# A change to a kernel

A Trainium2 kernel in Tile. Each change is traced through the code before it is run; then its result is given, and at the end why.

## The inputs

From the reference program:

~~~python
kernel_name = 'mk_adaln_d1_jaxref_r8_531f03'
~~~

The reference program's inputs, by name, type and shape:

~~~text
L0_attn_x: float32 [8, 512, 128]
L0_attn_ln1_g: float32 [128]
L0_attn_ln1_b: float32 [128]
L0_attn_ln2_g: float32 [128]
L0_attn_ln2_b: float32 [128]
L0_attn_att_time_mix: float32 [1, 1, 128]
L0_attn_att_combined_mix: float32 [1, 1, 128]
L0_attn_time_decay: float32 [128]
L0_attn_time_first: float32 [128]
L0_attn_Wk: float32 [128, 128]
L0_attn_Wv: float32 [128, 128]
L0_attn_Wr: float32 [128, 128]
L0_attn_Wo: float32 [128, 128]
L0_attn_ffn_time_mix: float32 [1, 1, 128]
L0_attn_ffn_combined_mix: float32 [1, 1, 128]
L0_attn_Fk: float32 [512, 128]
L0_attn_Fv: float32 [128, 512]
L0_attn_Fr: float32 [128, 128]
L0_ffn_w_router: float32 [16, 128]
L0_ffn_gate_up_proj: float32 [16, 128, 512]
L0_ffn_down_proj: float32 [16, 256, 128]
L0_ffn_w_gate: float32 [256, 128]
L0_ffn_w_up: float32 [256, 128]
L0_ffn_w_down: float32 [128, 256]
L0_c: float32 [8, 128]
L0_wmod: float32 [128, 768]
~~~

## The kernel

This version passes the check below.

~~~python
from contextlib import ExitStack
import concourse.bass as bass
import concourse.tile as tile
from concourse import mybir
from concourse._compat import with_exitstack
from concourse.ap import dram_disjoint_views
from concourse.masks import make_identity, make_upper_triangular
F32 = mybir.dt.float32
I32 = mybir.dt.int32
AF = mybir.ActivationFunctionType
ALU = mybir.AluOpType
AX = mybir.AxisListType
P = 128
NB, T, C = 8, 512, 128
NCH = T // P
NJ = NB * NCH
NE, FF = 16, 256
NBLK = NJ + NE - 1
NSLOT = NBLK * P
NTOK = NB * T
CW = C + 1
EPS = 1e-5
K_CLAMP = 60.0
GATE_MIN = 0.25
STAGGER = 3
_COLS = ["tm", "cm", "ftm", "fcm", "td", "tf", "g1", "b1", "g2", "b2"]
_ATT = [("Wk", 128), ("Wv", 128), ("Wr", 128), ("Wo", 128)]
_FFN = [("Fk", 512), ("Fr", 128), ("Fv", 512), ("router", 16)]
_SHARED = [("wg", 256), ("wu", 256), ("wd", 256)]
def _offsets(parts):
    out, at = {}, 0
    for name, n in parts:
        out[name] = (at, at + n)
        at += n
    return out, at
@with_exitstack
def kernel_body(
    ctx: ExitStack,
    tc: tile.TileContext,
    x: bass.AP,
    mod_in: bass.AP,
    cols_in: bass.AP,
    w_att: bass.AP,
    w_ffn: bass.AP,
    w_shared: bass.AP,
    w_exp: bass.AP,
    out: bass.AP,
):
    nc = tc.nc
    xbuf = nc.dram_tensor("sorted_in", [NSLOT, CW], F32, kind="Internal").ap()
    xviews = dram_disjoint_views(xbuf, NJ)
    ybuf = nc.dram_tensor("routed_out", [NTOK + NSLOT, C], F32, kind="Internal").ap()
    yviews = dram_disjoint_views(ybuf, NBLK)
    dpool = ctx.enter_context(tc.tile_pool(name="dram", bufs=1, space=bass.MemoryType.DRAM))
    modbuf = dpool.tile([NB, 6 * C], F32, name="modbuf")
    const = ctx.enter_context(tc.tile_pool(name="const", bufs=1))
    ps = ctx.enter_context(tc.tile_pool(name="ps", bufs=8, space=bass.MemoryType.PSUM))
    def bank(name):
        return ps.tile([P, 512], F32, tag="ps", name=name)
    mod_sb = const.tile([P, NB + 6 * C], F32, name="mod_sb")
    nc.sync.dma_start(out=mod_sb, in_=mod_in)
    x_all = const.tile([P, NJ, C], F32, name="x_all")
    xv = x.rearrange("b (c p) d -> b p c d", p=P)
    nc.scalar.dma_start(out=x_all[:, 0:NCH, :], in_=xv[0])
    cols = const.tile([P, len(_COLS)], F32, name="cols")
    nc.scalar.dma_start(out=cols, in_=cols_in)
    att_at, att_n = _offsets(_ATT)
    ffn_at, ffn_n = _offsets(_FFN)
    sh_at, sh_n = _offsets(_SHARED)
    att_sb = const.tile([P, att_n], F32, name="att_sb")
    nc.scalar.dma_start(out=att_sb, in_=w_att)
    nc.scalar.dma_start(out=x_all[:, NCH : 2 * NCH, :], in_=xv[1])
    ffn_sb = const.tile([P, ffn_n], F32, name="ffn_sb")
    nc.scalar.dma_start(out=ffn_sb, in_=w_ffn)
    sh_sb = const.tile([P, sh_n], F32, name="sh_sb")
    def att(name):
        return att_sb[:, att_at[name][0] : att_at[name][1]]
    def ffn(name):
        return ffn_sb[:, ffn_at[name][0] : ffn_at[name][1]]
    def shared(name):
        return sh_sb[:, sh_at[name][0] : sh_at[name][1]]
    def col(name):
        i = _COLS.index(name)
        return cols[:, i : i + 1]
    ident = const.tile([P, P], F32, name="ident")
    make_identity(nc, ident)
    tri = const.tile([P, P], F32, name="tri")
    make_upper_triangular(nc, tri, 1.0, diag=False)
    ones = const.tile([P, P], F32, name="ones")
    nc.gpsimd.memset(ones, 1.0)
    nhalf = const.tile([P, NCH], F32, name="nhalf")
    nc.gpsimd.memset(nhalf, -0.5)
    revidx = const.tile([P, NE], F32, name="revidx")
    nc.gpsimd.iota(revidx, [[-1, NE]], base=NE, channel_multiplier=0, allow_small_or_imprecise_dtypes=True)
    kidx = const.tile([P, NJ], F32, name="kidx")
    nc.gpsimd.iota(kidx, [[P, NJ]], base=0, channel_multiplier=0, allow_small_or_imprecise_dtypes=True)
    bidx = const.tile([P, NBLK], F32, name="bidx")
    nc.gpsimd.iota(bidx, [[1, NBLK]], base=0, channel_multiplier=0, allow_small_or_imprecise_dtypes=True)
    keep = const.tile([P, NE, NJ], F32, name="keep")
    nc.gpsimd.memset(keep, 1.0)
    nc.gpsimd.memset(keep[:, :, 0:1], 0.0)
    silu_c = const.tile([P, NB], F32, name="silu_c")
    nc.scalar.activation(silu_c, mod_sb[:, 0:NB], AF.Silu)
    mod8 = const.tile([NB, 6, C], F32, name="mod8")
    mod8f = mod8.rearrange("p a c -> p (a c)")
    for lo in range(0, 6 * C, 384):
        pm = bank(f"pm_{lo}")
        nc.tensor.matmul(pm[:NB, :384], lhsT=silu_c, rhs=mod_sb[:, NB + lo : NB + lo + 384], start=True, stop=True)
        nc.vector.tensor_copy(mod8f[:, lo : lo + 384], pm[:NB, :384])
    def gated(v, shape, name):
        sgn = const.tile(shape, F32, name=f"sgn_{name}")
        nc.vector.tensor_scalar(sgn, v, 0.0, 2.0, ALU.is_ge, ALU.mult)
        nc.vector.tensor_scalar_add(sgn, sgn, -1.0)
        mag = const.tile(shape, F32, name=f"mag_{name}")
        nc.vector.scalar_tensor_tensor(mag, v, -1.0, v, ALU.mult, ALU.max)
        nc.vector.scalar_tensor_tensor(v, mag, GATE_MIN, sgn, ALU.max, ALU.mult)
    for a in (1, 4):
        nc.vector.tensor_scalar_add(mod8[:, a, :], mod8[:, a, :], 1.0)
    gated(mod8[:, 5, :], [NB, C], "gb")
    nc.sync.dma_start(out=modbuf, in_=mod8f)
    mod_all = const.tile([P, NB, 6 * C], F32, name="mod_all")
    for b in range(NB):
        nc.sync.dma_start(out=mod_all[:, b, :], in_=modbuf[b].partition_broadcast(P))
        if b + 2 < NB:
            nc.sync.dma_start(out=x_all[:, (b + 2) * NCH : (b + 3) * NCH, :], in_=xv[b + 2])
    nc.sync.dma_start(out=sh_sb, in_=w_shared)
    def mod_of(b, a):
        return mod_all[:, b, a * C : (a + 1) * C].unsqueeze(1).to_broadcast([P, NCH, C])
    mod_cols = const.tile([P, 3, NB], F32, name="mod_cols")
    pmt = bank("pmt")
    for i in range(3):
        lo = NB + (2 + i) * C
        nc.tensor.matmul(pmt[:, i * NB : (i + 1) * NB], lhsT=mod_sb[:, lo : lo + C], rhs=silu_c, start=True, stop=True)
    nc.vector.tensor_copy(mod_cols, pmt[:, : 3 * NB].rearrange("p (a b) -> p a b", a=3))
    gated(mod_cols[:, 0, :], [P, NB], "ga")
    nc.vector.tensor_scalar_add(mod_cols[:, 2, :], mod_cols[:, 2, :], 1.0)
    zero = const.tile([P, NSLOT * CW // P // 3], F32, name="zero")
    nc.gpsimd.memset(zero, 0.0)
    xbuf_flat = xbuf.rearrange("(p k) c -> p (k c)", p=P)
    nz = NSLOT * CW // P // 3
    for i in range(3):
        nc.sync.dma_start(out=xbuf_flat[:, i * nz : (i + 1) * nz], in_=zero)
    half = C // 2
    coef = const.tile([P, 4], F32, name="coef")
    for i, (tm, cm) in enumerate((("tm", "cm"), ("ftm", "fcm"))):
        prev = coef[:, i : i + 1]
        nc.vector.tensor_scalar(prev, col(tm), -1.0, 1.0, ALU.mult, ALU.add)
        nc.vector.tensor_add(coef[0:half, i : i + 1], coef[0:half, i : i + 1], col(cm)[0:half])
    eu = coef[:, 2:3]
    ed = coef[:, 3:4]
    nc.scalar.activation(ed, col("td"), AF.Exp)
    nc.scalar.activation(ed, ed, AF.Exp, scale=-1.0)
    nc.scalar.activation(eu, col("tf"), AF.Exp)
    ed_bc = const.tile([P, T], F32, name="ed_bc")
    nc.vector.tensor_copy(ed_bc, ed.to_broadcast([P, T]))
    states = []
    for i in range(2):
        sa_ = const.tile([P, T + 1], F32, name=f"state_a{i}")
        sb_ = const.tile([P, T + 1], F32, name=f"state_b{i}")
        nc.gpsimd.memset(sa_[:, 0:1], 0.0)
        nc.gpsimd.memset(sb_[:, 0:1], 0.0)
        states.append((sa_, sb_))
    h2T = const.tile([P, NB, T], F32, name="h2T")
    xs_all = const.tile([P, NJ, CW], F32, name="xs_all")
    nc.gpsimd.iota(xs_all[:, :, C], [[P, NJ]], base=1, channel_multiplier=1, allow_small_or_imprecise_dtypes=True)
    spare = const.tile([P, NBLK], F32, name="spare")
    nc.gpsimd.iota(spare, [[P, NBLK]], base=NTOK + 1, channel_multiplier=1, allow_small_or_imprecise_dtypes=True)
    onehot = const.tile([P, NE, NJ], F32, name="onehot")
    first_ctx = ctx.enter_context(ExitStack())
    wk = first_ctx.enter_context(tc.tile_pool(name="wk", bufs=2))
    sm = first_ctx.enter_context(tc.tile_pool(name="sm", bufs=4))
    def tok(name, tag, bufs=None):
        return wk.tile([P, NCH, C], F32, tag=tag, name=name, bufs=bufs)
    def chan(name, tag, bufs=None):
        return wk.tile([P, T], F32, tag=tag, name=name, bufs=bufs)
    def moments(src, name):
        stats = sm.tile([P, NCH, 6], F32, tag="stats", name=f"st_{name}")
        mv = sm.tile([P, NCH, 2], F32, tag="mv", name=f"mv_{name}")
        for c in range(NCH):
            nc.vector.bn_stats(stats[:, c, :], src[:, c, :])
            nc.vector.bn_aggr(mv[:, c, :], stats[:, c, :])
        rstd = sm.tile([P, NCH], F32, tag="rstd", name=f"rstd_{name}")
        nc.gpsimd.tensor_scalar(rstd, mv[:, :, 1], EPS, 1.0, ALU.add, ALU.mult)
        nc.gpsimd.tensor_tensor(rstd, rstd, nhalf, ALU.pow)
        return mv, rstd
    def normed(src, mv, rstd, name):
        dst = tok(f"n_{name}", "normed", 4)
        for c in range(NCH):
            nc.vector.tensor_scalar(
                dst[:, c, :], src[:, c, :], mv[:, c, 0:1], rstd[:, c : c + 1], ALU.subtract, ALU.mult
            )
        return dst
    def transposed(src, name):
        pt = bank(f"pt_{name}")
        for c in range(NCH):
            nc.tensor.transpose(pt[:, c * P : (c + 1) * P], src[:, c, :], ident)
        return pt
    def mixed(xT, tm, prev, cm, name):
        xm = chan(f"xm_{name}", "xm", 3)
        nc.scalar.activation(xm, xT, AF.Copy, scale=tm)
        nc.vector.scalar_tensor_tensor(xm[:, 1:T], xT[:, 0 : T - 1], prev, xm[:, 1:T], ALU.mult, ALU.add)
        nc.vector.scalar_tensor_tensor(
            xm[half:P, 0 : T - 1], xT[half:P, 1:T], cm[half:P], xm[half:P, 0 : T - 1], ALU.mult, ALU.add
        )
        return xm
    def product(ws, rhss, name):
        pp = bank(f"pp_{name}")
        for i, (w, rhs) in enumerate(zip(ws, rhss)):
            nc.tensor.matmul(pp, lhsT=w, rhs=rhs, start=(i == 0), stop=(i == len(ws) - 1))
        return pp
    last = {}
    def by_token(srcs, ws, name):
        pp = bank(f"pb_{name}")
        for c in range(NCH):
            for i, (s, w) in enumerate(zip(srcs, ws)):
                last["pe"] = nc.tensor.matmul(
                    pp[:, c * P : (c + 1) * P], lhsT=s[:, c * P : (c + 1) * P], rhs=w,
                    start=(i == 0), stop=(i == len(ws) - 1),
                )
        return pp.rearrange("p (c d) -> p c d", c=NCH)
    def batch(b):
        js = slice(b * NCH, (b + 1) * NCH)
        xb = x_all[:, js, :]
        mom = moments(xb, f"h{b}")
        yield
        h = normed(xb, *mom, f"h{b}")
        nc.gpsimd.tensor_mul(h, h, mod_of(b, 1))
        nc.gpsimd.tensor_add(h, h, mod_of(b, 0))
        yield
        mom = moments(h, f"x1{b}")
        yield
        x1n = normed(h, *mom, f"x1{b}")
        pt = transposed(x1n, f"a{b}")
        x1T = chan(f"x1T{b}", "x1T", 3)
        nc.scalar.activation(x1T, pt, AF.Identity, bias=col("b1"), scale=col("g1"))
        yield
        xm = mixed(x1T, col("tm"), coef[:, 0:1], col("cm"), f"a{b}")
        yield
        pk = product([att("Wk")], [xm], f"k{b}")
        pv = product([att("Wv")], [xm], f"v{b}")
        pr = product([att("Wr")], [xm], f"r{b}")
        k = chan(f"k{b}", "k")
        nc.vector.tensor_scalar_min(k, pk, K_CLAMP)
        r = chan(f"r{b}", "r")
        nc.scalar.activation(r, pr, AF.Sigmoid)
        nc.scalar.activation(k, k, AF.Exp)
        yield
        kv = chan(f"kv{b}", "kv")
        nc.vector.tensor_mul(kv, k, pv)
        sa_, sb_ = states[b % 2]
        nc.vector.tensor_tensor_scan(sb_[:, 1 : T + 1], ed_bc, k, 0.0, ALU.mult, ALU.add)
        nc.vector.tensor_tensor_scan(sa_[:, 1 : T + 1], ed_bc, kv, 0.0, ALU.mult, ALU.add)
        yield
        den = chan(f"den{b}", "den")
        nc.vector.scalar_tensor_tensor(den, k, eu, sb_[:, 0:T], ALU.mult, ALU.add)
        nc.vector.reciprocal(den, den)
        num = chan(f"num{b}", "num")
        nc.vector.scalar_tensor_tensor(num, kv, eu, sa_[:, 0:T], ALU.mult, ALU.add)
        nc.vector.tensor_mul(num, num, den)
        nc.gpsimd.tensor_mul(num, num, r)
        yield
        x2 = by_token([x1T, num], [ident, att("Wo")], f"o{b}")
        yield
        mom = moments(x2, f"x3{b}")
        yield
        x3n = normed(x2, *mom, f"x3{b}")
        pt = transposed(x3n, f"c{b}")
        x3T = chan(f"x3T{b}", "x3T", 3)
        nc.scalar.activation(x3T, pt, AF.Identity, bias=col("b2"), scale=col("g2"))
        yield
        xm2 = mixed(x3T, col("ftm"), coef[:, 1:2], col("fcm"), f"c{b}")
        yield
        kk = wk.tile([P, NCH, T], F32, tag="kk", name=f"kk{b}")
        for i in range(NCH):
            pf = product([ffn("Fk")[:, i * P : (i + 1) * P]], [xm2], f"f{b}_{i}")
            nc.scalar.activation(kk[:, i, :], pf, AF.Relu)
            if i % 2:
                nc.scalar.activation(kk[:, i, :], kk[:, i, :], AF.Square)
            else:
                nc.vector.tensor_mul(kk[:, i, :], kk[:, i, :], pf)
            if i == 1:
                yield
        yield
        pr2 = product([ffn("Fr")], [xm2], f"r2{b}")
        r2 = chan(f"r2{b}", "r2")
        nc.scalar.activation(r2, pr2, AF.Sigmoid)
        pkv = product(
            [ffn("Fv")[:, i * P : (i + 1) * P] for i in range(NCH)], [kk[:, i, :] for i in range(NCH)], f"kv{b}"
        )
        ga = mod_cols[:, 0, b : b + 1]
        nc.scalar.activation(x3T, x3T, AF.Copy, scale=ga)
        yield
        nc.vector.scalar_tensor_tensor(r2, pkv, ga, r2, ALU.mult, ALU.mult)
        nc.vector.tensor_add(r2, r2, x3T)
        pt = transposed(r2.rearrange("p (c d) -> p c d", c=NCH), f"x5{b}")
        yield
        nc.vector.tensor_add(xb, xb, pt.rearrange("p (c d) -> p c d", c=NCH))
        mom = moments(xb, f"h2{b}")
        yield
        h2 = normed(xb, *mom, f"h2{b}")
        pt = transposed(h2, f"h2{b}")
        nc.scalar.activation(
            h2T[:, b, :], pt, AF.Identity, bias=mod_cols[:, 1, b : b + 1], scale=mod_cols[:, 2, b : b + 1]
        )
        nc.gpsimd.tensor_mul(h2, h2, mod_of(b, 4))
        nc.gpsimd.tensor_add(h2, h2, mod_of(b, 3))
        yield
        pl = bank(f"pl{b}")
        for c in range(NCH):
            nc.tensor.matmul(
                pl[:, c * NE : (c + 1) * NE], lhsT=h2T[:, b, c * P : (c + 1) * P], rhs=ffn("router"),
                start=True, stop=True,
            )
        yield
        logits = sm.tile([P, NCH, NE], F32, tag="logits", name=f"lg{b}")
        nc.vector.tensor_copy(logits, pl[:, : NCH * NE].rearrange("p (c e) -> p c e", c=NCH))
        best = sm.tile([P, NCH], F32, tag="best", name=f"best{b}")
        nc.vector.tensor_reduce(best, logits, AX.X, ALU.max)
        score = sm.tile([P, NCH], F32, tag="score", name=f"score{b}")
        nc.scalar.activation(score, best, AF.Sigmoid)
        for c in range(NCH):
            nc.scalar.activation(xs_all[:, b * NCH + c, 0:C], h2[:, c, :], AF.Copy, scale=score[:, c : c + 1])
        rev = revidx.unsqueeze(1).to_broadcast([P, NCH, NE])
        nc.vector.tensor_tensor(logits, logits, best.unsqueeze(2).to_broadcast([P, NCH, NE]), ALU.is_equal)
        nc.vector.tensor_mul(logits, logits, rev)
        first = sm.tile([P, NCH], F32, tag="first", name=f"first{b}")
        nc.vector.tensor_reduce(first, logits, AX.X, ALU.max)
        nc.vector.tensor_tensor(
            onehot[:, :, js].rearrange("p e c -> p c e"), rev,
            first.unsqueeze(2).to_broadcast([P, NCH, NE]), ALU.is_equal,
        )
    waiting, running, step = [batch(b) for b in range(NB)], [], 0
    while waiting or running:
        if waiting and step % STAGGER == 0:
            running.append(waiting.pop(0))
        step += 1
        for g in list(running):
            if next(g, running) is running:
                running.remove(g)
    first_ctx.close()
    wk = ctx.enter_context(tc.tile_pool(name="wk2", bufs=2, reuse_waits="tile"))
    oh_flat = onehot.rearrange("p e j -> p (e j)")
    pre = bank("pre")
    nc.tensor.matmul(pre, lhsT=tri, rhs=oh_flat, start=True, stop=True)
    tot = bank("tot")
    nc.tensor.matmul(tot, lhsT=ones, rhs=oh_flat, start=True, stop=True)
    cum = const.tile([P, NE, NJ], F32, name="cum")
    cum_flat = cum.rearrange("p e j -> p (e j)")
    nc.vector.tensor_tensor_scan(cum_flat, keep.rearrange("p e j -> p (e j)"), tot, 0.0, ALU.mult, ALU.add)
    big = const.tile([P, NBLK, NE], F32, name="big")
    nblk = const.tile([P, NE], F32, name="nblk")
    over = big.rearrange("p k e -> p (k e)")[:, : NE * NJ].rearrange("p (e j) -> p e j", e=NE)
    nc.vector.tensor_tensor(
        over, cum[:, :, NJ - 1 : NJ].to_broadcast([P, NE, NJ]), kidx.unsqueeze(1).to_broadcast([P, NE, NJ]), ALU.is_gt
    )
    nc.vector.tensor_reduce(nblk, over, AX.X, ALU.add)
    ends = const.tile([P, NE], F32, name="ends")
    nc.vector.tensor_tensor_scan(ends, ones[:, :NE], nblk, 0.0, ALU.mult, ALU.add)
    begin = const.tile([P, NE], F32, name="begin")
    nc.vector.tensor_sub(begin, ends, nblk)
    nc.vector.tensor_scalar_mul(begin, begin, float(P))
    past = const.tile([P, NBLK], F32, name="past")
    nc.vector.tensor_tensor(
        big, bidx.unsqueeze(2).to_broadcast([P, NBLK, NE]), ends.unsqueeze(1).to_broadcast([P, NBLK, NE]), ALU.is_ge
    )
    nc.vector.tensor_reduce(past, big, AX.X, ALU.add)
    wrow = const.tile([P, NBLK], I32, name="wrow")
    nc.vector.tensor_scalar(wrow, past, float(NE - 1), float(P), ALU.min, ALU.mult)
    nc.vector.tensor_sub(cum_flat, cum_flat, tot)
    nc.vector.tensor_add(cum_flat, cum_flat, pre)
    nc.vector.tensor_add(cum, cum, begin.unsqueeze(2).to_broadcast([P, NE, NJ]))
    nc.vector.tensor_mul(cum, cum, onehot)
    slot_f = const.tile([P, NJ], F32, name="slot_f")
    nc.vector.tensor_reduce(slot_f, cum.rearrange("p e j -> p j e"), AX.X, ALU.add)
    slot = const.tile([P, NJ], I32, name="slot")
    nc.vector.tensor_copy(slot, slot_f)
    for j in range(NJ):
        nc.gpsimd.indirect_dma_start(
            out=xviews[j],
            out_offset=bass.IndirectOffsetOnAxis(ap=slot[:, j : j + 1], axis=0),
            in_=xs_all[:, j, :],
            in_offset=None,
            bounds_check=NSLOT - 1,
        )
    for b in range(NB):
        js = slice(b * NCH, (b + 1) * NCH)
        acts = []
        for i in range(2):
            fs = slice(i * P, (i + 1) * P)
            pg = product([shared("wg")[:, fs]], [h2T[:, b, :]], f"sg{b}_{i}")
            pu = product([shared("wu")[:, fs]], [h2T[:, b, :]], f"su{b}_{i}")
            act = chan(f"sact{b}_{i}", f"sact{i}")
            last["act"] = nc.scalar.activation(act, pg, AF.Silu)
            nc.vector.tensor_mul(act, act, pu)
            acts.append(act)
        psh = by_token(acts, [shared("wd")[:, i * P : (i + 1) * P] for i in range(2)], f"sh{b}")
        sh = tok(f"sh{b}", "sh")
        nc.vector.tensor_mul(sh, psh, mod_of(b, 5))
        last["dve"] = nc.vector.tensor_add(x_all[:, js, :], x_all[:, js, :], sh)
    exp_pool = ctx.enter_context(tc.tile_pool(name="exp", bufs=2, reuse_waits="tile"))
    LOADS, PACK, AHEAD = 8, 4, 4
    ws, acts, places = {}, {}, {}
    xs_in = xT = py = None
    def load_weights(k):
        w = ws[k] = exp_pool.tile([P, 2 * FF + 2 * C], F32, tag="w", name=f"w{k}", bufs=AHEAD + 2)
        at = nc.sync.value_load(wrow[0:1, k : k + 1], min_val=0, max_val=(NE - 1) * P)
        nc.sync.dma_start(out=w, in_=w_exp[bass.ds(at, P), :])
    def rows_in(k):
        nonlocal xs_in
        n = min(LOADS, NBLK - k)
        xs_in = exp_pool.tile([P, LOADS, CW], F32, tag="xs_in", name=f"xs_in{k}")
        nc.sync.dma_start(
            out=xs_in[:, :n, :], in_=xbuf[k * P : (k + n) * P, :].rearrange("(k p) c -> p k c", p=P)
        )
        to = exp_pool.tile([P, LOADS], F32, tag="to", name=f"to{k}")
        nc.vector.tensor_scalar(to[:, :n], xs_in[:, :n, C], 0.0, None, ALU.is_equal)
        nc.vector.tensor_mul(to[:, :n], to[:, :n], spare[:, k : k + n])
        nc.vector.tensor_add(to[:, :n], to[:, :n], xs_in[:, :n, C])
        place = exp_pool.tile([P, LOADS], I32, tag="place", name=f"place{k}")
        nc.vector.tensor_scalar_add(place[:, :n], to[:, :n], -1.0)
        for i in range(n):
            places[k + i] = place[:, i : i + 1]
    def first_half(k):
        nonlocal xT
        if k % LOADS == 0:
            rows_in(k)
        q = k % PACK
        if q == 0:
            n = min(PACK, NBLK - k)
            px = bank(f"px{k}")
            for i in range(n):
                nc.tensor.transpose(px[:, i * P : (i + 1) * P], xs_in[:, k % LOADS + i, 0:C], ident)
            xT = exp_pool.tile([P, PACK * P], F32, tag="xT", name=f"xT{k}")
            nc.scalar.copy(xT[:, : n * P], px[:, : n * P])
        pg = bank(f"pg{k}")
        for i in range(4):
            nc.tensor.matmul(
                pg[:, i * P : (i + 1) * P], lhsT=ws[k][:, i * P : (i + 1) * P], rhs=xT[:, q * P : (q + 1) * P],
                start=True, stop=True,
            )
        act = acts[k] = exp_pool.tile([P, FF], F32, tag="act", name=f"act{k}", bufs=3)
        nc.scalar.activation(act, pg[:, :FF], AF.Silu)
        nc.vector.tensor_mul(act, act, pg[:, FF:])
    def second_half(k):
        nonlocal py
        q = k % PACK
        if q == 0:
            py = bank(f"py{k}")
        for i in range(2):
            nc.tensor.matmul(
                py[:, q * P : (q + 1) * P], lhsT=acts[k][:, i * P : (i + 1) * P],
                rhs=ws[k][:, 2 * FF + i * C : 2 * FF + (i + 1) * C], start=(i == 0), stop=(i == 1),
            )
        if q == PACK - 1 or k == NBLK - 1:
            n, k0 = q + 1, k - q
            yt = exp_pool.tile([P, PACK, C], F32, tag="yt", name=f"yt{k0}")
            nc.vector.tensor_copy(yt[:, :n, :], py[:, : n * P].rearrange("p (k d) -> p k d", d=C))
            for i in range(n):
                nc.gpsimd.indirect_dma_start(
                    out=yviews[k0 + i],
                    out_offset=bass.IndirectOffsetOnAxis(ap=places[k0 + i], axis=0),
                    in_=yt[:, i, :],
                    in_offset=None,
                    bounds_check=NTOK + NSLOT - 1,
                )
    for k in range(AHEAD):
        load_weights(k)
    with tc.issue_after(last["pe"].ins), tc.issue_after(last["dve"].ins), tc.issue_after(last["act"].ins):
        for k in range(NBLK + 1):
            if k + AHEAD < NBLK:
                load_weights(k + AHEAD)
            if k < NBLK:
                first_half(k)
            if k:
                second_half(k - 1)
    for b in range(NB):
        js = slice(b * NCH, (b + 1) * NCH)
        y = tok(f"y{b}", "y", NB)
        nc.sync.dma_start(out=y, in_=ybuf[b * T : (b + 1) * T, :].rearrange("(c p) d -> p c d", p=P))
        (nc.gpsimd if b % 2 else nc.vector).tensor_mul(y, y, mod_of(b, 5))
        nc.vector.tensor_add(y, y, x_all[:, js, :])
        nc.scalar.dma_start(out=out[b].rearrange("(c p) d -> p c d", p=P), in_=y)
def _lay_out(i):
    import numpy as np
    a = {k: np.asarray(v) for k, v in i.items()}
    L, M = "L0_attn_", "L0_ffn_"
    def chunks(w):
        return w.reshape(-1, P, w.shape[1]).transpose(1, 0, 2).reshape(P, -1)
    def joined(*xs):
        return np.ascontiguousarray(np.concatenate(xs, axis=1))
    gate_up = a[M + "gate_up_proj"].reshape(NE * P, 2 * FF)
    down = a[M + "down_proj"].reshape(NE, 2, P, C).transpose(0, 2, 1, 3).reshape(NE * P, 2 * C)
    return {
        "x": np.ascontiguousarray(a[L + "x"]),
        "mod_in": joined(a["L0_c"].T, a["L0_wmod"]),
        "cols_in": np.stack(
            [
                a[L + n].reshape(-1)
                for n in (
                    "att_time_mix", "att_combined_mix", "ffn_time_mix", "ffn_combined_mix", "time_decay", "time_first",
                    "ln1_g", "ln1_b", "ln2_g", "ln2_b",
                )
            ],
            axis=1,
        ),
        "w_att": joined(*(a[L + n].T for n in ("Wk", "Wv", "Wr", "Wo"))),
        "w_ffn": joined(a[L + "Fk"].T, a[L + "Fr"].T, chunks(a[L + "Fv"].T), a[M + "w_router"].T),
        "w_shared": joined(a[M + "w_gate"].T, a[M + "w_up"].T, chunks(a[M + "w_down"].T)),
        "w_exp": joined(gate_up, down),
    }
def kernel(**inputs):
    import concourse.bacc as bacc
    from concourse.bass_utils import run_bass_kernel_spmd
    nc = bacc.Bacc("TRN2", target_bir_lowering=False, num_devices=1)
    arrays, args = {}, []
    for name, arr in _lay_out(inputs).items():
        arrays[f"in_{name}"] = arr
        args.append(nc.dram_tensor(f"in_{name}", arr.shape, mybir.dt.from_np(arr.dtype), kind="ExternalInput").ap())
    args.append(nc.dram_tensor("out_dram", (NB, T, C), F32, kind="ExternalOutput").ap())
    with tile.TileContext(nc) as tc:
        kernel_body(tc, *args)
    r = run_bass_kernel_spmd(nc, [arrays], core_ids=[0])
    return r.results[0]["out_dram"]
~~~

## The check

Each version is built for the chip and then run in the instruction-level simulator with its race detector on. The run must end, and the outputs must be finite and agree with the reference within bounds. A version can fail by a data race, a semaphore race, a deadlock, NaN or inf, wrong values, a read of memory that it has not written, or a refusal by the build. The simulator fills memory that was never written with NaN and refuses most reads of bytes that still belong to an earlier tile. Tile gives a tile its slot at its first write; tiles of one tag take their slots in the order in which the code first writes them, while other ready work may be reordered; a deadlock over slots is found when the kernel is built.

## Change 1, to the kernel above

~~~diff
--- before.py
+++ after.py
@@ -1,3 +1,4 @@
+import math
 from contextlib import ExitStack
 import concourse.bass as bass
 import concourse.tile as tile
@@ -21,6 +22,7 @@
 CW = C + 1
 EPS = 1e-5
 K_CLAMP = 60.0
+E_CLAMP = math.exp(K_CLAMP)
 GATE_MIN = 0.25
 STAGGER = 3
 _COLS = ["tm", "cm", "ftm", "fcm", "td", "tf", "g1", "b1", "g2", "b2"]
@@ -100,7 +102,9 @@
     nc.gpsimd.memset(keep, 1.0)
     nc.gpsimd.memset(keep[:, :, 0:1], 0.0)
     silu_c = const.tile([P, NB], F32, name="silu_c")
-    nc.scalar.activation(silu_c, mod_sb[:, 0:NB], AF.Silu)
+    nc.scalar.activation(silu_c, mod_sb[:, 0:NB], AF.Tanh, scale=0.5)
+    nc.vector.tensor_scalar(silu_c, silu_c, 0.5, 0.5, ALU.mult, ALU.add)
+    nc.vector.tensor_mul(silu_c, silu_c, mod_sb[:, 0:NB])
     mod8 = const.tile([NB, 6, C], F32, name="mod8")
     mod8f = mod8.rearrange("p a c -> p (a c)")
     for lo in range(0, 6 * C, 384):
@@ -134,6 +138,9 @@
     nc.vector.tensor_copy(mod_cols, pmt[:, : 3 * NB].rearrange("p (a b) -> p a b", a=3))
     gated(mod_cols[:, 0, :], [P, NB], "ga")
     nc.vector.tensor_scalar_add(mod_cols[:, 2, :], mod_cols[:, 2, :], 1.0)
+    ga_half = const.tile([P, NB], F32, name="ga_half")
+    nc.vector.tensor_scalar_mul(ga_half, mod_cols[:, 0, :], 0.5)
+    nc.vector.tensor_scalar_mul(att("Wo"), att("Wo"), 0.5)
     zero = const.tile([P, NSLOT * CW // P // 3], F32, name="zero")
     nc.gpsimd.memset(zero, 0.0)
     xbuf_flat = xbuf.rearrange("(p k) c -> p (k c)", p=P)
@@ -182,12 +189,15 @@
         rstd = sm.tile([P, NCH], F32, tag="rstd", name=f"rstd_{name}")
         nc.gpsimd.tensor_scalar(rstd, mv[:, :, 1], EPS, 1.0, ALU.add, ALU.mult)
         nc.gpsimd.tensor_tensor(rstd, rstd, nhalf, ALU.pow)
-        return mv, rstd
-    def normed(src, mv, rstd, name):
+        shift = sm.tile([P, NCH], F32, tag="shift", name=f"shift_{name}")
+        nc.gpsimd.tensor_scalar(shift, mv[:, :, 0], -1.0, 0.0, ALU.mult, ALU.add)
+        nc.gpsimd.tensor_mul(shift, shift, rstd)
+        return shift, rstd
+    def normed(src, shift, rstd, name):
         dst = tok(f"n_{name}", "normed", 4)
         for c in range(NCH):
-            nc.vector.tensor_scalar(
-                dst[:, c, :], src[:, c, :], mv[:, c, 0:1], rstd[:, c : c + 1], ALU.subtract, ALU.mult
+            nc.scalar.activation(
+                dst[:, c, :], src[:, c, :], AF.Identity, bias=shift[:, c : c + 1], scale=rstd[:, c : c + 1]
             )
         return dst
     def transposed(src, name):
@@ -224,8 +234,8 @@
         mom = moments(xb, f"h{b}")
         yield
         h = normed(xb, *mom, f"h{b}")
-        nc.gpsimd.tensor_mul(h, h, mod_of(b, 1))
-        nc.gpsimd.tensor_add(h, h, mod_of(b, 0))
+        nc.vector.tensor_mul(h, h, mod_of(b, 1))
+        nc.vector.tensor_add(h, h, mod_of(b, 0))
         yield
         mom = moments(h, f"x1{b}")
         yield
@@ -240,10 +250,10 @@
         pv = product([att("Wv")], [xm], f"v{b}")
         pr = product([att("Wr")], [xm], f"r{b}")
         k = chan(f"k{b}", "k")
-        nc.vector.tensor_scalar_min(k, pk, K_CLAMP)
+        nc.scalar.activation(k, pk, AF.Exp)
         r = chan(f"r{b}", "r")
-        nc.scalar.activation(r, pr, AF.Sigmoid)
-        nc.scalar.activation(k, k, AF.Exp)
+        nc.scalar.activation(r, pr, AF.Tanh, scale=0.5)
+        nc.vector.tensor_scalar_min(k, k, E_CLAMP)
         yield
         kv = chan(f"kv{b}", "kv")
         nc.vector.tensor_mul(kv, k, pv)
@@ -257,7 +267,7 @@
         num = chan(f"num{b}", "num")
         nc.vector.scalar_tensor_tensor(num, kv, eu, sa_[:, 0:T], ALU.mult, ALU.add)
         nc.vector.tensor_mul(num, num, den)
-        nc.gpsimd.tensor_mul(num, num, r)
+        nc.vector.scalar_tensor_tensor(num, r, 1.0, num, ALU.add, ALU.mult)
         yield
         x2 = by_token([x1T, num], [ident, att("Wo")], f"o{b}")
         yield
@@ -274,24 +284,21 @@
         for i in range(NCH):
             pf = product([ffn("Fk")[:, i * P : (i + 1) * P]], [xm2], f"f{b}_{i}")
             nc.scalar.activation(kk[:, i, :], pf, AF.Relu)
-            if i % 2:
-                nc.scalar.activation(kk[:, i, :], kk[:, i, :], AF.Square)
-            else:
-                nc.vector.tensor_mul(kk[:, i, :], kk[:, i, :], pf)
+            nc.scalar.activation(kk[:, i, :], kk[:, i, :], AF.Square)
             if i == 1:
                 yield
         yield
         pr2 = product([ffn("Fr")], [xm2], f"r2{b}")
         r2 = chan(f"r2{b}", "r2")
-        nc.scalar.activation(r2, pr2, AF.Sigmoid)
+        nc.scalar.activation(r2, pr2, AF.Tanh, scale=0.5)
         pkv = product(
             [ffn("Fv")[:, i * P : (i + 1) * P] for i in range(NCH)], [kk[:, i, :] for i in range(NCH)], f"kv{b}"
         )
         ga = mod_cols[:, 0, b : b + 1]
         nc.scalar.activation(x3T, x3T, AF.Copy, scale=ga)
         yield
-        nc.vector.scalar_tensor_tensor(r2, pkv, ga, r2, ALU.mult, ALU.mult)
-        nc.vector.tensor_add(r2, r2, x3T)
+        nc.vector.scalar_tensor_tensor(r2, r2, 1.0, pkv, ALU.add, ALU.mult)
+        nc.vector.scalar_tensor_tensor(r2, r2, ga_half[:, b : b + 1], x3T, ALU.mult, ALU.add)
         pt = transposed(r2.rearrange("p (c d) -> p c d", c=NCH), f"x5{b}")
         yield
         nc.vector.tensor_add(xb, xb, pt.rearrange("p (c d) -> p c d", c=NCH))
@@ -302,8 +309,6 @@
         nc.scalar.activation(
             h2T[:, b, :], pt, AF.Identity, bias=mod_cols[:, 1, b : b + 1], scale=mod_cols[:, 2, b : b + 1]
         )
-        nc.gpsimd.tensor_mul(h2, h2, mod_of(b, 4))
-        nc.gpsimd.tensor_add(h2, h2, mod_of(b, 3))
         yield
         pl = bank(f"pl{b}")
         for c in range(NCH):
@@ -317,9 +322,13 @@
         best = sm.tile([P, NCH], F32, tag="best", name=f"best{b}")
         nc.vector.tensor_reduce(best, logits, AX.X, ALU.max)
         score = sm.tile([P, NCH], F32, tag="score", name=f"score{b}")
-        nc.scalar.activation(score, best, AF.Sigmoid)
+        nc.scalar.activation(score, best, AF.Tanh, scale=0.5)
+        nc.vector.tensor_scalar(score, score, 0.5, 0.5, ALU.mult, ALU.add)
+        ph = transposed(h2T[:, b, :].rearrange("p (c d) -> p c d", c=NCH), f"xs{b}")
         for c in range(NCH):
-            nc.scalar.activation(xs_all[:, b * NCH + c, 0:C], h2[:, c, :], AF.Copy, scale=score[:, c : c + 1])
+            nc.scalar.activation(
+                xs_all[:, b * NCH + c, 0:C], ph[:, c * P : (c + 1) * P], AF.Copy, scale=score[:, c : c + 1]
+            )
         rev = revidx.unsqueeze(1).to_broadcast([P, NCH, NE])
         nc.vector.tensor_tensor(logits, logits, best.unsqueeze(2).to_broadcast([P, NCH, NE]), ALU.is_equal)
         nc.vector.tensor_mul(logits, logits, rev)
~~~

### Trace

1. The hunks in order.
 - `import math` and `E_CLAMP = math.exp(K_CLAMP)` add a Python constant.
 - `silu_c` [128,8] is built from Tanh plus two VectorE ops.
 - `ga_half` [128,8] is a new const tile, and `att("Wo")` is halved in place.
 - `moments` makes a new `shift` tile (pool `sm`, 4 slots, [128,4]) and returns it instead of `mv`; `normed` moves to ScalarE.
 - The `h` modulation moves from GpSimd to VectorE.
 - `k` is exponentiated before the clamp, and `r` becomes tanh.
 - `num` is multiplied by `r + 1`.
 - The `kk` square always runs on ScalarE.
 - `r2` becomes tanh, and its combination is rewritten with `ga_half`.
 - The `h2` modulation is removed.
 - `score` comes from tanh, a new PSUM tile `ph` (tag `ps`) holds transposes of `h2T`, and `xs_all` is written from `ph`.

2. `silu_c`. With t = tanh(x/2), `0.5*t + 0.5` is sigmoid(x), and the last multiply by `mod_sb[:, 0:NB]` gives x·sigmoid(x). All three writes go to the same tile before the first matmul that names it. Tile orders ACT to DVE to PE through the tile accesses, and the operands are fp32 SBUF [128,8]. The value is silu.

3. Does halving `Wo` reach another reader, or come before the load? `att_sb` is filled by `nc.scalar.dma_start(out=att_sb, in_=w_att)` earlier in the code, so the in-place VectorE op is a tracked read after that write. Only `by_token([x1T, num], [ident, att("Wo")], ...)` reads columns 384:512, once per batch, and the halving runs once outside `batch`. `num` carries (tanh(x/2)+1) = 2·sigmoid(x). The factor 2·0.5 is 1, and the `ident` term is untouched.

4. `ga_half` is taken after `gated(mod_cols[:, 0, :], ...)`, so it is half the gated value. Old result: `pkv*ga*sig + x3T*ga`. New: `r2 = (t+1)*pkv = 2*sig*pkv`, then `r2*ga_half + x3T`, where `x3T` was already scaled by `ga`. Equal. The first op has one PSUM tensor, `pkv`. The Trainium skill's PSUM page allows VectorE at most one PSUM tensor input, so this is legal. The second op has none in PSUM.

5. `normed`. `shift = (mean * -1 + 0) * rstd`, and Identity computes `rstd*x + shift = (x-mean)*rstd`. Each `bias` and `scale` is a [128,1] fp32 slice. The sources are `xb` (SBUF), `h` (SBUF), `x2` (PSUM) and `xb`. ScalarE may read PSUM, and GpSimd touches only `mv`, `shift`, `rstd` and `nhalf` in SBUF. Both `shift` and `rstd` are fully written for columns 0..3 before `normed` reads them. `x2` is also read by `bn_stats` on VectorE, but the ScalarE read needs the statistics through `mv`, `rstd` and `shift`, and Tile adds same-bank ordering.

6. Can the four `shift` slots deadlock? Numbering phases by yields, moments occur at phases 0, 2, 9, 16 and their `normed` at 1, 3, 10, 17. With `STAGGER = 3` the phases present in one step share a residue mod 3.
 - Residue 0 step: phase 9 allocates, phase 3 consumes the tile made at phase 2, phase 0 allocates. Peak 3.
 - Residue 1 step: phase 16 allocates, then phases 10 and 1 consume the two left over. Peak 3.
 - Residue 2 step: phase 17 consumes one, then phase 2 allocates. Peak 1.
 The first batch gives fewer, and the last ones drain. Three of four slots are the most held. `mv` is now released sooner, at the GpSimd read.

7. The `normed` tag has 4 slots. Formerly `h2` stayed from phase 17 to 19; now its last reader is the transpose in phase 17. `h` spans phases 1 to 3, and `x1n`, `x3n` end in their own phase. Demand drops.

8. Can the eighth PSUM slot run out with `ph`? `ph` is first written in phase 19, which shares its step with phases 16, 13, 10, 7, 4, 1, and the oldest batch is written first. Tiles carried into that step are `pl` (phase 18), the `x5` transpose (phase 15, read at 16) and `x2` (phase 8, read at 9 and 10). The copy into `logits` releases `pl` before `ph`. So three carried banks plus `ph` is four of eight, and the readers of `ph` stand directly after it. No later tile has to be written first.

9. Is `ph` the right data? `h2T[:, b, :]` is channels by 512 tokens. Rearranged to [128,4,128], slice c is tokens 128c..128c+127, and the transpose lands token-major in `pt[:, c*P:(c+1)*P]`. Four times 128 fp32 is 2 KiB, one bank. `h2T` holds `n*mod_cols[:,2] + mod_cols[:,1]`. `mod_cols` rows come from `(2+i)*C`, so i=1 is chunk 3 and i=2 is chunk 4 with 1 added. The deleted lines used `mod_of(b, 4)` (also plus 1) and `mod_of(b, 3)`. Same quantity. Only columns 0:128 of `xs_all` are written, and column 128 keeps its iota.

10. `score` is scaled to 0.5t+0.5 before the four Copy activations read it. `best` is still used unchanged in `is_equal`. Routing uses logits from the same matmul, with only rounding-level changes in `normed`.

11. Does Exp before the clamp bring inf? Exp overflows fp32 above about 88. Below that, min(exp(k), e^60) equals exp(min(k,60)), and e^60 ≈ 1.14e26 is finite. `pk` is a product of a mixed layer norm and `Wk`; passing 88 would need very large weights, and the input draw is not printed. Even inf would be clamped to a finite value before `kv`. Exp reads `pk` from PSUM and writes SBUF, legal.

12. `kk`: Relu then Square on ScalarE, equal to relu(x)·x. The `h` modulation on VectorE uses the same SBUF operands in the same order before `moments(h)`. Space grows by one 32-byte const and a few 16-byte slots against 208 KiB; const, `wk` and `sm` total about 192 KB, over 15 KiB below.

13. Forecast: the algebra of each half-factor cancels, each new tile has its writer ahead, and slot counts hold. The riskiest new access is the `ph` PSUM tile late in the pipeline; the preceding `nc.vector.tensor_copy(logits, ...)`, which frees `pl`, and the immediate Copy reads close it. The remaining doubt is a routing tie flipped by rounding. A pass is expected.

Verdict before the run: it passes the check (chance of passing: 90 in 100).

### Result

The version produced NaN or inf.

~~~text
NonfiniteError: dt.float32@pp_k0_264_set:[[512, 128], [1, 512]]_acted has 46 nonfinite elements, 0.0701904296875%
~~~

## Trying a fix

The check stops on 46 nonfinite elements in the `_acted` result for `pp_k0`, the bank of `product([att("Wk")], [xm], f"k{b}")` in batch 0. Its shape, 128 by 512, gives 65536 elements, and 46 of them are 0.0701904296875%. The change's `nc.scalar.activation(k, pk, AF.Exp)` takes the raw product, and fp32 exp overflows above about 88.7, so inf is likely. The later `nc.vector.tensor_scalar_min(k, k, E_CLAMP)` would bound it, but the check refuses the activation's own result. Step 11 named this overflow and wrongly relied on that later minimum. The repair must bound the exponent before Exp: `K_CLAMP` on `pk`, then Exp in place. No other Exp was moved ahead of a bound; the new Tanh calls are bounded by themselves.

~~~diff
--- before.py
+++ after.py
@@ -251,8 +251,8 @@
         pr = product([att("Wr")], [xm], f"r{b}")
         k = chan(f"k{b}", "k")
-        nc.scalar.activation(k, pk, AF.Exp)
+        nc.vector.tensor_scalar_min(k, pk, K_CLAMP)
         r = chan(f"r{b}", "r")
         nc.scalar.activation(r, pr, AF.Tanh, scale=0.5)
-        nc.vector.tensor_scalar_min(k, k, E_CLAMP)
+        nc.scalar.activation(k, k, AF.Exp)
         yield
         kv = chan(f"kv{b}", "kv")
~~~

Exp now sees at most 60, so its result is at most about 1.14e26, which is finite, and `kv` and both scans get the values of the passing kernel. No tile, bank or slot is added, and VectorE still takes one PSUM input. `E_CLAMP` is left unused. The first fault stopped the run in batch 0, so a later one could be hidden: a routing tie flipped by rounding, or the reordered gate. The traced algebra makes both unlikely. Chance of passing: 88 in 100.

The patched version passed the check.

The pass confirms that bounding `pk` before Exp removes the fault and that nothing later was hidden; it was not run on a chip. The patch cures it and gives up only Exp's place ahead of the clamp. "get the values of the passing kernel" is too strong: `normed` now rounds differently upstream, so they agree only up to rounding.

## Why change 1 failed

The rule that decides the case is that a nonfinite result of an activation fails the check, even when it is only an intermediate. The check's text lists "NaN or inf" as a failure, and the message shows that it stops at an activation's result, not only at an output. Before the change, `nc.vector.tensor_scalar_min(k, pk, K_CLAMP)` stood between the product and Exp and kept the argument at or below 60.

On a chip (not run) the next VectorE op would replace inf by `E_CLAMP` before `kv` or either scan reads `k`, so by the code's arithmetic only the checker objects. The Trainium skill's ScalarE page gives exp of +Inf as +Inf and says exp overflows far positive; how VectorE's min treats inf is taken from the arithmetic, not from a run.

The trace in hindsight. Step 11 stated the overflow bound correctly, then assumed without support that "passing 88 would need very large weights". Its remark "Even inf would be clamped to a finite value before `kv`" answers a question about the output, while the check also fails on inf along the way.

The printed code gave the warning: `K_CLAMP = 60.0` was applied to `pk` ahead of Exp, and the change removed the only bound on that argument. The weights and the input draw are not printed, so the 46 elements could not be counted beforehand; the exposed intermediate could be seen. Step 13 then ranked the `ph` tile and a routing tie above it.

Step 3 calls the in-place halving of `att("Wo")` a tracked read; it is a write too. Its conclusion is unaffected: the patched version keeps that line, as it does the `shift` slots and `ph`. Step 6 gives a peak of 3 for the residue 0 step; in the order of the code it is 2, since phase 3 consumes its tile before phase 0 allocates. The most held is still three, from the residue 1 step. Step 10 places the rounding-level changes ahead of the logits only in `normed`; the Tanh forms of `silu_c`, `r` and `r2` also lie ahead of them and can round differently. The run passed with all of them.

To carry over. When a change moves a clamp from an exponential's argument to its result, keep a bound on the argument unless the code or the inputs show that it stays below overflow, because this check rejects inf in an intermediate even when the next instruction would make it finite.
